# A change to a kernel

A Trainium2 kernel in raw Bass. Each change is traced through the code before it is run; then its result is given, and at the end why.

## The inputs

From the reference program:

~~~python
kernel_name = 'mk_decoder_postln_d2_seqx_r8_44b737'
~~~

The reference program's inputs, by name, type and shape:

~~~text
x: float32 [32, 64, 256]
ctx_1024: float32 [32, 64, 128]
mask_BxS2_bf1: bool [32, 64]
L0_attn_Wq: float32 [256, 256]
L0_attn_Wk: float32 [16, 256]
L0_attn_Wv: float32 [16, 256]
L0_attn_Wo: float32 [256, 256]
L0_xattn_Wq: float32 [256, 2048]
L0_xattn_Wk: float32 [128, 2048]
L0_xattn_Wv: float32 [128, 2048]
L0_xattn_Wo: float32 [2048, 256]
L0_xattn_gq: float32 [128]
L0_xattn_gk: float32 [128]
L0_ffn_w_gate: int8 [256, 1024]
L0_ffn_w_up: int8 [256, 1024]
L0_ffn_w_down: int8 [1024, 256]
L0_ffn_s_gate: float32 [1024]
L0_ffn_s_up: float32 [1024]
L0_ffn_s_down: float32 [256]
L1_attn_Wq_c: float32 [256, 64]
L1_attn_Wq_up: float32 [64, 2048]
L1_attn_Wk: float32 [256, 128]
L1_attn_Wv: float32 [256, 128]
L1_attn_W_comp: float32 [4096, 128]
L1_attn_q_norm_w: float32 [128]
L1_attn_k_norm_w: float32 [128]
L1_attn_sink: float32 [16]
L1_attn_Wg: float32 [4, 512, 256]
L1_attn_Wo: float32 [1024, 256]
L1_xattn_Wq: float32 [256, 2048]
L1_xattn_Wk: float32 [128, 1024]
L1_xattn_Wv: float32 [128, 1024]
L1_xattn_Wo: float32 [2048, 256]
L1_ffn_wq_gate: int32 [704, 256]
L1_ffn_s_gate: float32 [704]
L1_ffn_wq_up: int32 [704, 256]
L1_ffn_s_up: float32 [704]
L1_ffn_wq_down: int32 [256, 704]
L1_ffn_s_down: float32 [256]
~~~

## The kernel

This version passes the check below. Parts that the changes do not touch are left out, as marked.

~~~python
from contextlib import ExitStack
import concourse.bass as bass
from concourse import mybir
F32 = mybir.dt.float32
BF16 = mybir.dt.bfloat16
I32 = mybir.dt.int32
I8 = mybir.dt.int8
U8 = mybir.dt.uint8
ALU = mybir.AluOpType
ACT = mybir.ActivationFunctionType
AX = mybir.AxisListType
P = 128
B, T, D = 32, 64, 256
NT = B * T // P
NC = 4
CT = NT // NC
CN = CT * P
CB = CN // T
KD = D // P
H = 16
HD = 128
NU = H // 2
NB = 4
W1 = T + NB
# ... lines 25 to 46 left out
def build(nc, a, out):
    ctx = ExitStack()
    with ctx:
# ... lines 50 to 54 left out
        Xc = sb("Xc", [P, CT, D])
        XT = sb("XT", [P, KD, CN])
# ... lines 57 to 60 left out
        WL = sb("WL", [P, 8192])
        WU = sb("WU", [P, 8192])
        Eflat = sb("E", [P, 2 * 2 * CT * W1])
        PT = sb("PT", [P, 2 * CN])
        OT = sb("OT", [P, 2, 2 * CN])
        Y = sb("Y", [P, CT, D])
        ident = sb("ident", [P, P])
        identb = sb("identb", [P, P], BF16)
        causal = sb("causal", [P, T])
        causalb = sb("causalb", [P, 8, T], BF16)
# ... lines 71 to 76 left out
        ones = sb("ones", [P, P])
# ... lines 78 to 82 left out
        kwB = sb("kwB", [32, HD])
# ... lines 84 to 96 left out
        ckv = sb("ckv", [32, HD])
        ckt = sb("ckt", [32, HD])
        cks = sb("cks", [32, 4])
        eps5, eps6, eps6b = sb("eps5", [P, 1]), sb("eps6", [P, 1]), sb("eps6b", [P, 1])
        ps = ctx.enter_context(nc.psum_tensor("ps", [P, 8, CN], F32))
# ... lines 102 to 122 left out
        comp_w = view(R1, 3840, 16 * KD, HD)
# ... lines 124 to 143 left out
        q0T = view(WL, 0, 2, CN)
# ... lines 145 to 147 left out
        qT = view(WL, 0, H, CN)
        kT = view(WU, 0, H, CN)
        krms, krs = PT[:, 0:CN], PT[:, CN:2 * CN]
        SQ, KSQ = (OT[:, j, :].rearrange("p (s m) -> p s m", s=2) for j in range(2))
        qcT = view(WU, 0, CN)
        keysT = view(WU, 512, CB, W1)
# ... lines 154 to 156 left out
        l1t1, l1t2, l1k = (view(WU, 2080 + CN * j, CN) for j in range(3))
        q1T = view(WU, 0, 2, 2 * CN)
        e0 = view(WL, 2816, 2, CN)
# ... lines 160 to 162 left out
        d_x, d_const, d_a0, d_x0, d_x0o, d_f0 = (sem(n) for n in ("d_x", "d_const", "d_a0", "d_x0", "d_x0o", "d_f0"))
        d_l1, d_l1o, d_x1o, d_f1, d_ctx, d_ck, d_out = (
# ... lines 165 to 167 left out
        xc_ready, xt_psum, xt_ready = (sem(n) for n in ("xc_ready", "xt_psum", "xt_ready"))
        y_done, y_read, ln_var, ln_log, ln_std, ln_done = (sem(n) for n in ("y_done", "y_read", "ln_var", "ln_log", "ln_std", "ln_done"))
        fuse_mm, fuse_cp = sem("fuse_mm"), sem("fuse_cp")
        f0_cvt, f1_cvt = sem("f0_cvt"), sem("f1_cvt")
        class Unit:
            def __init__(s, n):
                s.q_mm, s.q_ready, s.s_done, s.s_free, s.sub, s.tanh, s.exp, s.cexp = (
                    sem(f"{n}_{w}") for w in ("q_mm", "q_ready", "s_done", "s_free", "sub", "tanh", "exp", "cexp"))
                s.p_ready, s.t_done, s.pt_ready, s.v_done, s.ot_ready, s.o_done = (
                    sem(f"{n}_{w}") for w in ("p_ready", "t_done", "pt_ready", "v_done", "ot_ready", "o_done"))
                s.ot_ready2 = sem(f"{n}_ot_ready2")
        U0, U1, U3, U4 = Unit("sa0"), Unit("xa0"), Unit("sa1"), Unit("xa1")
        a0_w, a0_mm, a0_q, a0_k, a0_v, a0_vbd, a0_kbd = (
            sem(f"a0_{w}") for w in ("w", "mm", "q", "k", "v", "vbd", "kbd"))
        x_qmm, x_kmm, x_qsq, x_qcp, x_ksq, x_ksum, x_kln, x_krs, x_krdy, x_qsum = (
# ... lines 183 to 193 left out
        def bank(i, n=CN):
            return ps[:, i, 0:n]
        def two(i):
            return ps[:, i:i + 2, :]
# ... lines 198 to 200 left out
        def _(sp):
# ... lines 202 to 239 left out
            def load_ctx(c):
                sp.dma_start(ctxT[:], a["ctxT"][:, bass.ts(c, CN)]).then_inc(d_ctx, 16)
# ... lines 242 to 254 left out
            with sp.Fori(0, NC) as c:
                sp.wait_ge(l_ckv, c + 1)
                for b in range(CB):
                    sp.dma_start(vals[T:W1, b, :], ckv[NB * b:NB * b + NB, :]).then_inc(d_ck, 16)
# ... lines 259 to 278 left out
        def _(g):
            order = Order(g, g_own)
            def fetch(L, c):
                if L == 0:
                    g.wait_ge(d_x, 32)
                else:
                    g.wait_ge(ln_done, c + (L - 1) * NC + 1)
                g.wait_ge(xt_psum, c + L * NC + 1)
                g.tensor_copy(Xc[:], X[:, bass.ts(c, CT), :]).then_inc(xc_ready, 1)
            g.memset(ones[:], 1.0).then_inc(const_g, 1)
# ... lines 289 to 291 left out
            with g.Fori(0, NC) as c:
                fetch(0, c)
                g.wait_ge(a0_k, c + 1)
                g.wait_ge(d_const, N_CONST)
                for b in range(CB):
# ... lines 297 to 305 stand in the diff
            with g.Fori(0, NC) as c:
                fetch(3, c)
# ... lines 308 to 340 stand in the diff
                pe.wait_ge(U.p_ready, n + 1)
                if u >= 1:
                    pe.wait_ge(U.ot_ready, n)
                    pe.wait_ge(U.ot_ready2, n)
                mm(ps[:, 4, 0:1], identb[:], identb[:, 0:1], start=True, stop=True)
# ... lines 346 to 352 left out
                last.then_inc(U.t_done, 1)
            def weigh(U, u, n, w, values=None):
                pe.wait_ge(U.pt_ready, n + 1)
# ... lines 356 to 366 left out
                last.then_inc(U.v_done, 1)
            def q_rms(n, k):
                pe.wait_ge(r_row, n + k * NC + 1)
                mm(ps[:, 4, 0:1], identb[:], identb[:, 0:1], start=True, stop=True)
                for t in range(CT):
                    last = pe.transpose(ps[:, 4, t * H:(t + 1) * H], rrow[:, t * P:(t + 1) * P], ident[0:H, 0:H])
                last.then_inc(r_T, 1)
                pe.wait_ge(r_rq, n + k * NC + 1)
            def project(U, L, c, u, n, wo):
                pe.wait_ge(U.ot_ready, n + 1)
                pe.wait_ge(U.ot_ready2, n + 1)
                if u == 0:
                    pe.wait_ge(y_read, c + L * NC + 1)
                for h in range(2):
                    for t in range(CT):
                        last = mm(Yp[:, t, :], OT[:, u % 2, h * CN + t * P:h * CN + (t + 1) * P], wo(2 * u + h),
                                  start=(u == 0 and h == 0 and t % 2 == 0), stop=(u == NU - 1 and h == 1),
                                  skip_group_check=True)
                last.then_inc(y_done if u == NU - 1 else U.o_done, 1)
            pe.wait_ge(const_v, 1)
            pe.wait_ge(const_g, 2)
# ... lines 388 to 395 stand in the diff
                        last = mm(bank((2, 0, 1)[i]), w, XT[:, k, :], start=k == 0, stop=k == 1)
                    last.then_inc(a0_mm, 1)
                for b in range(CB):
                    for j in range(2):
                        for k in range(KD):
                            last = mm(ps[64 * j:64 * j + 64, 4, b * 32 + 16 * j:b * 32 + 16 * j + 16],
                                      XT[:, k, b * T:(b + 1) * T], a0v_w[:, k, :], start=k == 0, stop=k == 1,
                                      skip_group_check=True)
                last.then_inc(a0_v, 1)
                def score0(u, n):
                    t, hf = u // 2, u % 2
# ... lines 407 to 424 stand in the diff
                def weigh0(u, n):
                    pe.wait_ge(U0.pt_ready, n + 1)
                    if u == 0:
                        pe.wait_ge(a0_vbd, c + 1)
                    for m in range(4):
                        for j in range(2):
                            last = mm(ps[32 * m:32 * m + 32, 5, j * T:(j + 1) * T], v0bd[:, 2 * (u // 2) + j, :],
                                      PT[:, m * P + j * T:m * P + (j + 1) * T], start=True, stop=True,
                                      skip_group_check=True)
                    last.then_inc(U0.v_done, 1)
                def project0(u, n):
                    t, hf = u // 2, u % 2
                    pe.wait_ge(U0.ot_ready, n + 1)
                    if u == 0:
                        pe.wait_ge(y_read, c + 1)
# ... lines 440 to 457 stand in the diff
                mm(bank(h % 2, D), x0_vT[:, h, :], x0_o[:, h, :], start=True, stop=True).then_inc(fuse_mm, 1)
# ... lines 459 to 470 stand in the diff
                    mm(bank(5), ones[:], KSQ[:, h % 2, :], start=True, stop=True).then_inc(x_ksum, 1)
                for h in range(H + 1):
                    if h < H:
                        if h >= 2:
                            pe.wait_ge(x_qcp, c * H + h - 1)
                            pe.wait_ge(x_qsq, c * H + h - 1)
# ... lines 477 to 495 stand in the diff
                        project(U1, 1, c, u - 2, n - 2, lambda h: xvo_w[:, h, :])
# ... lines 497 to 506 stand in the diff
                                pe.wait_ge(f_hid[i], c * nj + j - 1)
                            for s, w in ((0, wg), (2, wu)):
                                for k in range(KD):
                                    last = mm(ps[0:m, s + j % 2, :], w[:, k, j * P:j * P + m], XT[:, k, :],
                                              start=k == 0, stop=k == 1)
                            last.then_inc(f_mm[i], 1)
                        if j >= 1:
                            m = sizes[j - 1]
                            pe.wait_ge(f_hid[i], c * nj + j)
                            if j == 1:
                                pe.wait_ge(y_read, c + L * NC + 1)
                            for t in range(CT):
# ... lines 519 to 524 stand in the diff
            for h in range(H):
                if h >= 2:
                    pe.wait_ge(fuse_cp, H + h - 1)
                for k in range(KD):
                    last = mm(bank(h % 2, D), g_wgT[:, 2 * (h // 4) + k, (h % 4) * P:(h % 4 + 1) * P],
                              g_wo[:, 2 * (h // 4) + k, :], start=k == 0, stop=k == 1)
                last.then_inc(fuse_mm, 1)
# ... lines 532 to 538 stand in the diff
                for k in range(KD):
# ... lines 540 to 550 stand in the diff
                                  v1_w[:, k, :], start=k == 0, stop=k == 1, skip_group_check=True)
                last.then_inc(l_vmm, 1)
# ... lines 553 to 583 stand in the diff
                        project(U3, 3, c, u - 2, n - 2, lambda h: go_w[:, h, :])
# ... lines 585 to 590 stand in the diff
                    mm(ps[:, 0, k * P:(k + 1) * P], x1_qT[:, h, k * P:(k + 1) * P], x1_kT[:, h // 2, :],
                       start=True, stop=True, skip_group_check=True)
# ... lines 593 to 599 stand in the diff
                        pe.wait_ge(U4.q_ready, n)
                    for h in range(2):
                        for k in range(KD):
                            last = mm(bank(h), x1a_w[:, KD * (2 * u + h) + k, :], XT[:, k, :], start=k == 0, stop=k == 1)
                    last.then_inc(U4.q_mm, 1)
                query(0, c * NU)
                for u in range(NU + 2):
                    n = c * NU + u
                    if u < NU:
                        pe.wait_ge(U4.q_ready, n + 1)
                        score(U4, u, n, lambda h, b: q1T[:, u % 2, h * CN + b * T:h * CN + (b + 1) * T],
# ... lines 611 to 616 stand in the diff
                        weigh(U4, u - 1, n - 1, T)
                    if u >= 2:
                        project(U4, 4, c, u - 2, n - 2, lambda h: x1vo_w[:, h, :])
            pe.wait_ge(f1_cvt, 2)
            ffn(1, 5, FF1_SIZES, f1g_w, f1u_w, f1d_w)
# ... lines 622 to 630 stand in the diff
                act.wait_ge(ln_log, c + L * NC + 1)
                act_(rstd[:], std[:], ACT.Exp, scale=-0.5).then_inc(ln_std, 1)
            def unit_copy(U, u, n, w):
                act.wait_ge(U.t_done, n + 1)
                if u >= 1:
                    act.wait_ge(U.v_done, n)
                if w == T:
                    act_(PT[:, 0:CN].rearrange("p (h m) -> p h m", h=2), ps[:, 4:6, 0:2 * P], ACT.Copy).then_inc(U.pt_ready, 1)
                else:
                    act_(PT[0:w, :].rearrange("p (h m) -> p h m", h=2), ps[0:w, 4:6, :], ACT.Copy).then_inc(U.pt_ready, 1)
            def out_copy(U, u, n, per):
                act.wait_ge(U.v_done, n + 1)
                if u >= 2:
                    act.wait_ge(U.o_done, per)
                dst = OT[:, u % 2, :].rearrange("p (h g q m) -> p q h g m", h=2, g=2, q=2)[:, 1]
                act_(dst, ps[:, 5, :].rearrange("p (h g m) -> p h g m", h=2, g=2), ACT.Copy).then_inc(U.ot_ready2, 1)
            def q_rms(n, k, scale, bias):
                act_(rrow[:], ps[0:H, 4, :], ACT.Ln, scale=scale, bias=bias).then_inc(r_ln, 1)
# ... lines 649 to 656 stand in the diff
                for u in range(NU + 1):
                    n = c * NU + u
                    if u < NU:
                        act.wait_ge(U0.sub, n + 1)
                        act_(e0[:, u % 2, :], e0[:, u % 2, :], ACT.Exp, scale=0.25).then_inc(U0.exp, 1)
                    if u >= 1:
                        act.wait_ge(U0.t_done, n)
# ... lines 664 to 686 stand in the diff
                            act.wait_ge(x_krs, c * H + h - 1)
                        act_(krms, bank(5), ACT.Ln, scale=1.0 / HD, bias=eps5[:, 0:1]).then_inc(x_kln, 1)
                        act.wait_ge(x_kln, c * H + h)
# ... lines 690 to 697 stand in the diff
                        act.wait_ge(U1.sub, n + 1)
                        act_(E64[:, u % 2], E64[:, u % 2], ACT.Exp, scale=HD ** -0.5).then_inc(U1.exp, 1)
                    if u >= 1:
                        unit_copy(U1, u - 1, n - 1, T)
                        out_copy(U1, u - 1, n - 1, c * (NU - 1) + u - 2)
# ... lines 703 to 737 stand in the diff
                        act.wait_ge(l_qsum, c * H + h - 1)
                    act_(SQ[:, h % 2, :], bank(h % 4), ACT.Square).then_inc(l_qsq, 1)
# ... lines 740 to 745 stand in the diff
                        act.wait_ge(U3.s_free, n + 1)
                        act_(E[:, u % 2, :, :, 0:T], E[:, u % 2, :, :, 0:T], ACT.Tanh, scale=1.0 / 50.0).then_inc(U3.tanh, 1)
                        act.wait_ge(U3.tanh, n + 1)
                        for h in range(2):
                            act_(E[:, u % 2, h, :, 0:T], E[:, u % 2, h, :, 0:T], ACT.Exp, scale=50.0,
# ... lines 751 to 756 stand in the diff
                ln_sqrt(3, c)
            for h in range(H):
                act.wait_ge(fuse_mm, 2 * H + h + 1)
# ... lines 760 to 766 stand in the diff
                        act.wait_ge(U4.s_done, n - 1)
                    act_(q1T[:, u % 2, :].rearrange("p (h m) -> p h m", h=2), two(0), ACT.Copy).then_inc(U4.q_ready, 1)
                q_copy(0, c * NU)
                for u in range(NU + 1):
                    n = c * NU + u
                    if u < NU:
                        act.wait_ge(U4.s_free, n + 1)
# ... lines 774 to 779 stand in the diff
                        out_copy(U4, u - 1, n - 1, c * (NU - 1) + u - 2)
                ln_sqrt(4, c)
            ffn(1, 5, FF1_SIZES, sg1)
        @block.vector
        def _(v):
            order = Order(v, v_own)
            tt, ts_, red = v.tensor_tensor, v.tensor_scalar, v.tensor_reduce
            def layer_norm(L, c, scale_row=None):
                v.wait_ge(y_done, c + L * NC + 1)
                if scale_row is None:
                    tt(Y[:], Yp, X[:, bass.ts(c, CT), :], ALU.add).then_inc(y_read, 1)
                else:
                    tt(Y[:], Yp, scale_row.unsqueeze(1).broadcast_to([P, CT, D]), ALU.mult).then_inc(y_read, 1)
                v.wait_ge(y_read, c + L * NC + 2)
# ... lines 794 to 801 left out
                v.wait_ge(ln_std, c + L * NC + 1)
# ... lines 803 to 807 left out
                v.wait_ge(ln_done, c + L * NC + 1)
# ... lines 809 to 811 left out
            def out_copy(U, u, n, per):
                v.wait_ge(U.v_done, n + 1)
                if u >= 2:
                    v.wait_ge(U.o_done, per)
                dst = OT[:, u % 2, :].rearrange("p (h g q m) -> p q h g m", h=2, g=2, q=2)[:, 0]
                v.tensor_copy(dst, ps[:, 4, :].rearrange("p (h g m) -> p h g m", h=2, g=2)).then_inc(U.ot_ready, 1)
# ... lines 818 to 828 left out
            v.tensor_copy(causalb[:], causal[:].unsqueeze(1).broadcast_to([P, 8, T])).then_inc(const_v, 1)
# ... lines 830 to 834 left out
            tt(a0q_w[:, 0:KD, :], a0q_w[:, 0:KD, :], a0q_w[:, KD:2 * KD, :], ALU.add).then_inc(a0_w, 1)
            with v.Fori(0, NC) as c:
                order.enter(c, 1 + NU * 3 + LN_N)
                v.wait_ge(a0_mm, c * 3 + 3)
                v.tensor_copy(k0T, bank(1)).then_inc(a0_k, 1)
                v.wait_ge(a0_v, c + 1)
                for j in range(2):
                    cp = v.tensor_copy(v0bd[64 * j:64 * j + 64, :, 16 * j:16 * j + 16],
                                       ps[64 * j:64 * j + 64, 4, 0:CB * 32].rearrange("p (b n) -> p b n", n=32)[:, :, 16 * j:16 * j + 16])
# ... lines 844 to 859 stand in the diff
                    tt(e, e, b8(rs[:]), ALU.mult).then_inc(U0.p_ready, 1)
                    if u >= 1:
                        v.wait_ge(U0.v_done, n)
                        if u >= 3:
                            v.wait_ge(U0.o_done, c * (NU - 1) + u - 2)
                        v.tensor_copy(OT[:, (u - 1) % 2, 0:P], ps[:, 5, 0:P]).then_inc(U0.ot_ready, 1)
                v.wait_ge(U0.v_done, c * NU + NU)
                v.wait_ge(U0.o_done, c * (NU - 1) + NU - 2)
# ... lines 868 to 875 stand in the diff
                if u >= 2:
                    v.wait_ge(U.t_done, n - 1)
                tt(e, s, bc(mx[:]), ALU.subtract).then_inc(U.s_free, 1)
                if scale is not None:
                    v.wait_ge(U.s_free, n + 1)
                    tt(e, e, scale, ALU.mult).then_inc(U.sub, 1)
            def softmax_back(U, u, n, any_=None):
                e = E64[:, u % 2]
                v.wait_ge(U.exp, n + 1)
                order.then(red(sm[:].rearrange("p (h t) -> p h t", h=2), e, AX.X, ALU.add))
                order.then(v.reciprocal(rs[:], sm[:]))
                if any_ is not None:
                    order.then(tt(rs[:].rearrange("p (h t) -> p h t", h=2), rs[:].rearrange("p (h t) -> p h t", h=2),
                                  any_, ALU.mult))
                tt(e, e, bc(rs[:]), ALU.mult).then_inc(U.p_ready, 1)
            def rq_copy(n, k):
                v.wait_ge(r_T, n + k * NC + 1)
                v.tensor_copy(rq[:].rearrange("p t h -> p (t h)"), ps[:, 4, 0:CT * H]).then_inc(r_rq, 1)
                v.wait_ge(r_rq, n + k * NC + 1)
            def rq_of(u, w):
                return rq[:, :, 2 * u:2 * u + 2].rearrange("p t h -> p h t").unsqueeze(3).broadcast_to([P, 2, CT, w])
            with v.Fori(0, NC) as c:
                order.enter(c, NU * 3 + LN_N)
                for h in range(H + 1):
                    if h < H:
                        v.wait_ge(x_qsq, c * H + h + 1)
                        v.tensor_copy(qT[:, h, :], bank(h % 2)).then_inc(x_qcp, 1)
                    if h >= 1:
                        v.wait_ge(x_krs, c * H + h)
                        v.scalar_tensor_tensor(out=kT[:, h - 1, :], in0=bank(2 + (h - 1) % 2), scalar=gqk_c, in1=krs,
                                               op0=ALU.mult, op1=ALU.mult).then_inc(x_krdy, 1)
                rq_copy(c, 0)
# ... lines 908 to 914 stand in the diff
                layer_norm(1, c)
            order.leave(NC)
            def ffn(i, L, sizes, su, row):
                nj = len(sizes)
                with v.Fori(0, NC) as c:
                    order.enter(c, 1 + LN_N)
                    for j, m in enumerate(sizes):
                        v.wait_ge(f_silu[i], c * nj + j + 1)
                        if j >= 2:
                            v.wait_ge(f_down[i], c * (nj - 1) + j - 1)
                        v.scalar_tensor_tensor(out=hidT[0:m, j % 2, :], in0=ps[0:m, 2 + j % 2, :], scalar=su[0:m, j:j + 1],
                                               in1=silu_b[0:m, j % 2, :], op0=ALU.mult, op1=ALU.mult).then_inc(f_hid[i], 1)
# ... lines 927 to 930 left out
            with v.Fori(0, NC) as c:
                order.enter(c, 4 + NU * 12 + LN_N)
                cosb = cos1[:].unsqueeze(1).broadcast_to([64, CB, T])
                sinb = sin1[:].unsqueeze(1).broadcast_to([64, CB, T])
                r3 = lambda x: x.rearrange("p (b t) -> p b t", t=T)
                v.wait_ge(l_ksq, c + 1)
                order.then(tt(r3(l1t1[0:64, :]), r3(ps[0:64, 0, :]), cosb, ALU.mult))
                order.then(tt(r3(l1t2[0:32, :]), r3(ps[32:64, 0, :]), sinb[32:64], ALU.mult))
# ... lines 939 to 952 stand in the diff
                    if h >= 2:
                        v.wait_ge(l_qrdy, c * H + h - 1)
                    v.wait_ge(l_qsq, c * H + h + 1)
                    i = h % 4
                    tt(r3(qT[0:64, h, :]), r3(ps[0:64, i, :]), cosb, ALU.mult)
                    tt(r3(SQr[h % 2][0:32, :]), r3(ps[32:64, i, :]), sinb[32:64], ALU.mult)
                    tt(r3(SQr[h % 2][32:64, :]), r3(ps[0:32, i, :]), sinb[0:32], ALU.mult).then_inc(l_qhalf, 1)
                rq_copy(c, 1)
# ... lines 961 to 967 stand in the diff
                            v.wait_ge(U3.t_done, n - 1)
                        tt(e, s, rq_of(u, W1), ALU.mult).then_inc(U3.s_free, 1)
                        v.wait_ge(U3.s_free, n + 1)
                        for h in range(2):
                            order.then(tt(cb[:, h, :, 0:NB], e[:, h, :, T:W1],
                                          blockmask[:].unsqueeze(1).broadcast_to([P, CT, NB]), ALU.add))
                        order.then(v.tensor_copy(cb[:, :, :, NB:NB + 1].rearrange("p h t k -> p h (t k)"),
                                                 sinkB[:, 2 * u:2 * u + 2].unsqueeze(2).broadcast_to([P, 2, CT])))
                        order.then(red(mx[:].rearrange("p (h t) -> p h t", h=2), cb[:], AX.X, ALU.max))
                        tt(cb[:], cb[:], bc(mx[:], NB + 1), ALU.subtract).then_inc(U3.sub, 1)
                        v.wait_ge(U3.exp, 2 * n + 2)
# ... lines 979 to 985 left out
                        v.wait_ge(U3.cexp, n + 1)
                        order.then(red(mx[:].rearrange("p (h t) -> p h t", h=2), cb[:], AX.X, ALU.add))
                        order.then(v.reciprocal(sm[:], mx[:]))
                        tt(e[:, :, :, T:W1], cb[:, :, :, 0:NB], bc(sm[:], NB), ALU.mult).then_inc(U3.p_ready, 1)
# ... lines 990 to 1031 left out
def layouts(i):
# ... lines 1033 to 1037 left out
    qT, kT = g["L0_attn_Wq"].T, g["L0_attn_Wk"].T
# ... lines 1039 to 1079 left out
~~~

## The check

Each version is built for the chip and then run in the instruction-level simulator with its race detector on. The run must end, and the outputs must be finite and agree with the reference within bounds. A version can fail by a data race, a semaphore race, a deadlock, NaN or inf, wrong values, a read of memory that it has not written, or a refusal by the build. The simulator fills memory that was never written with NaN and refuses most reads of bytes that still belong to an earlier tile.

## Change 1, to the kernel above

~~~diff
--- before.py
+++ after.py
@@ -297,9 +297,10 @@
                     g.tensor_tensor(kbd[:, b, :].rearrange("p (h k) -> p h k", k=T),
                                     k0T[:, b * T:(b + 1) * T].unsqueeze(1).broadcast_to([P, 8, T]),
                                     headmask[:].unsqueeze(2).broadcast_to([P, 8, T]), ALU.mult).then_inc(a0_kbd, 1)
+            fetch(1, 0)
             g.wait_ge(d_f0, 48)
             g.tensor_copy(R2[:, 2080:8224], raw0.bitcast(I8)).then_inc(f0_cvt, 1)
-            with g.Fori(0, NC) as c:
+            with g.Fori(1, NC) as c:
                 fetch(1, c)
             with g.Fori(0, NC) as c:
                 fetch(2, c)
@@ -308,33 +309,36 @@
                 for h in range(H):
                     g.wait_ge(l_qhalf, c * H + h + 1)
                     g.tensor_tensor(qT[0:64, h, :], qT[0:64, h, :], SQr[h % 2][0:64, :], ALU.add).then_inc(l_qrdy, 1)
+            fetch(4, 0)
             g.wait_ge(y_done, 4 * NC)
             g.wait_ge(d_f1, 64)
             g.tensor_scalar(R1[:, 0:4096], raw1[:, 0:4096], -128.0, None, ALU.add).then_inc(f1_cvt, 1)
             g.tensor_scalar(R1[0:64, 4096:4352], raw1[0:64, 4096:4352], -128.0, None, ALU.add).then_inc(f1_cvt, 1)
-            with g.Fori(0, NC) as c:
+            with g.Fori(1, NC) as c:
                 fetch(4, c)
             with g.Fori(0, NC) as c:
                 fetch(5, c)
         @block.tensor
         def _(pe):
             mm = pe.matmul
-            def transposes(L, c):
+            def transposes(L, c, b=0):
                 pe.wait_ge(xc_ready, c + L * NC + 1)
                 for k in range(KD):
                     for t in range(CT):
-                        last = pe.transpose(ps[:, k, t * P:(t + 1) * P], Xc[:, t, k * P:(k + 1) * P], ident[:])
+                        last = pe.transpose(ps[:, b + k, t * P:(t + 1) * P], Xc[:, t, k * P:(k + 1) * P], ident[:])
                 last.then_inc(xt_psum, 1)
-                pe.wait_ge(xt_ready, c + L * NC + 1)
-            def score(U, u, n, lhs, rhs, w, mask=None):
-                if u >= 1:
+            def score(U, u, n, lhs, rhs, w, mask=None, deep=False):
+                s = 2 - 2 * (u % 2) if deep else 2
+                if deep and u >= 2:
+                    pe.wait_ge(U.s_free, n - 1)
+                if not deep and u >= 1:
                     pe.wait_ge(U.s_free, n)
                 for h in range(2):
                     if mask is not None:
-                        mm(ps[:, 2 + h, 0:CT * T], identb[:], mask, start=True, stop=False, skip_group_check=True)
+                        mm(ps[:, s + h, 0:CT * T], identb[:], mask, start=True, stop=False, skip_group_check=True)
                     for b in range(CB):
                         r, t = 64 * (b % 2), b // 2
-                        last = mm(ps[r:r + 64, 2 + h, t * w:(t + 1) * w], lhs(h, b), rhs(h, b),
+                        last = mm(ps[r:r + 64, s + h, t * w:(t + 1) * w], lhs(h, b), rhs(h, b),
                                   start=mask is None, stop=True, skip_group_check=True)
                 last.then_inc(U.s_done, 1)
             def turn(U, u, n, w):
@@ -388,8 +392,9 @@
             pe.wait_ge(d_const, N_CONST)
             pe.wait_ge(d_a0, 96)
             pe.wait_ge(a0_w, 1)
+            transposes(0, 0)
             with pe.Fori(0, NC) as c:
-                transposes(0, c)
+                pe.wait_ge(xt_ready, c + 1)
                 for i in range(3):
                     for k in range(KD):
                         w = a0q_w[:, k, i * P:(i + 1) * P] if i < 2 else a0k_w[:, k, :]
@@ -407,18 +412,16 @@
                     if u == 0:
                         pe.wait_ge(a0_q, c * 2 + 2)
                         pe.wait_ge(a0_kbd, c * CB + CB)
-                    if u >= 1:
-                        pe.wait_ge(U0.sub, n)
-                    mm(bank(2), identb[:], causalb[:].rearrange("p h k -> p (h k)"), start=True, stop=False,
+                    if u >= 2:
+                        pe.wait_ge(U0.sub, n - 1)
+                    mm(bank(2 + u % 2), identb[:], causalb[:].rearrange("p h k -> p (h k)"), start=True, stop=False,
                        skip_group_check=True)
                     for j in range(2):
-                        last = mm(ps[64 * j:64 * j + 64, 2, :], q0T[:, hf, t * P + 64 * j:t * P + 64 * j + 64],
+                        last = mm(ps[64 * j:64 * j + 64, 2 + u % 2, :], q0T[:, hf, t * P + 64 * j:t * P + 64 * j + 64],
                                   kbd[:, 2 * t + j, :], start=False, stop=True, skip_group_check=True)
                     last.then_inc(U0.s_done, 1)
                 def turn0(u, n):
                     pe.wait_ge(U0.p_ready, n + 1)
-                    if u >= 1:
-                        pe.wait_ge(U0.ot_ready, n)
                     for m in range(4):
                         last = pe.transpose(ps[:, 4, m * P:(m + 1) * P], e0[:, u % 2, m * P:(m + 1) * P], ident[:])
                     last.then_inc(U0.t_done, 1)
@@ -440,18 +443,21 @@
                     last = mm(Yp[:, t, :], OT[:, u % 2, 0:P], a0o_w[:, hf, :], start=(hf == 0 and t % 2 == 0),
                               stop=hf == 1, skip_group_check=True)
                     last.then_inc(y_done if u == NU - 1 else U0.o_done, 1)
-                for u in range(NU + 2):
+                score0(0, c * NU)
+                pe.wait_ge(a0_vbd, c + 1)
+                for u in range(NU):
                     n = c * NU + u
-                    if u < NU:
-                        score0(u, n)
-                    if u == 0:
-                        pe.wait_ge(a0_vbd, c + 1)
-                    if 1 <= u <= NU:
-                        turn0(u - 1, n - 1)
-                        weigh0(u - 1, n - 1)
-                    if u >= 2:
-                        project0(u - 2, n - 2)
+                    if u < NU - 1:
+                        score0(u + 1, n + 1)
+                    turn0(u, n)
+                    if u == NU - 1:
+                        transposes(0, c + 1)
+                    if u >= 1:
+                        project0(u - 1, n - 1)
+                    weigh0(u, n)
+                project0(NU - 1, c * NU + NU - 1)
             pe.wait_ge(d_x0o, 32)
+            pe.wait_ge(xt_ready, NC + 1)
             for h in range(H):
                 if h >= 2:
                     pe.wait_ge(fuse_cp, h - 1)
@@ -459,12 +465,13 @@
             pe.wait_ge(fuse_cp, H)
             pe.wait_ge(d_x0, 32)
             with pe.Fori(0, NC) as c:
-                transposes(1, c)
+                pe.wait_ge(xt_ready, c + NC + 1)
                 pe.wait_ge(d_ctx, c * 32 + 32)
-                def sums(h):
+                def q_sums(h):
                     pe.wait_ge(x_qsq, c * H + h + 1)
                     mm(ps[0:H, 4, :], onehot[:, h, :], SQ[:, h % 2, :], start=h == 0, stop=h == H - 1,
                        skip_group_check=True).then_inc(x_qsum, 1)
+                def k_sums(h):
                     pe.wait_ge(x_ksq, c * H + h + 1)
                     if h >= 1:
                         pe.wait_ge(x_kln, c * H + h)
@@ -477,19 +484,25 @@
                         for k in range(KD):
                             last = mm(bank(h % 2), xq_w[:, k, h * HD:(h + 1) * HD], XT[:, k, :], start=k == 0, stop=k == 1)
                         last.then_inc(x_qmm, 1)
+                    if h >= 1:
+                        k_sums(h - 1)
+                    if h < H:
                         if h >= 2:
                             pe.wait_ge(x_krdy, c * H + h - 1)
                         mm(bank(2 + h % 2), xk_w[:, h * HD:(h + 1) * HD], ctxT[:], start=True, stop=True).then_inc(x_kmm, 1)
                     if h >= 1:
-                        sums(h - 1)
+                        q_sums(h - 1)
+                pe.wait_ge(x_qcp, c * H + H)
+                transposes(1, c + 1)
                 pe.wait_ge(x_krdy, c * H + H)
-                pe.wait_ge(x_qcp, c * H + H)
-                q_rms(c, 0)
                 for u in range(NU + 2):
                     n = c * NU + u
+                    if u == 1:
+                        q_rms(c, 0)
+                        pe.wait_ge(xt_ready, c + NC + 2)
                     if u < NU:
                         score(U1, u, n, lambda h, b: qT[:, 2 * u + h, b * T:(b + 1) * T],
-                              lambda h, b: kT[:, 2 * u + h, b * T:(b + 1) * T], T)
+                              lambda h, b: kT[:, 2 * u + h, b * T:(b + 1) * T], T, deep=True)
                     if 1 <= u <= NU:
                         turn(U1, u - 1, n - 1, T)
                     if u >= 2:
@@ -497,10 +510,12 @@
                     if 1 <= u <= NU:
                         weigh(U1, u - 1, n - 1, T)
             def ffn(i, L, sizes, wg, wu, wd):
-                with pe.Fori(0, NC) as c:
-                    transposes(L, c)
-                    nj = len(sizes)
+                nj = len(sizes)
+                def chunk(c, more):
+                    pe.wait_ge(xt_ready, c + L * NC + 1)
                     for j in range(nj + 1):
+                        if j == nj and more:
+                            transposes(L, c + 1, 4)
                         if j < nj:
                             m = sizes[j]
                             if j >= 2:
@@ -519,6 +534,11 @@
                                 last = mm(Yp[:, t, :], hidT[0:m, (j - 1) % 2, t * P:(t + 1) * P], wd[0:m, j - 1, :],
                                           start=(j == 1 and t % 2 == 0), stop=j == nj, skip_group_check=True)
                             last.then_inc(y_done if j == nj else f_down[i], 1)
+                whole = NC if L == 2 else NC - 1
+                with pe.Fori(0, whole) as c:
+                    chunk(c, True)
+                if whole < NC:
+                    chunk(NC - 1, False)
             pe.wait_ge(f0_cvt, 1)
             ffn(0, 2, [P] * FF0, f0g_w, f0u_w, f0d_w)
             pe.wait_ge(d_l1o, 32)
@@ -532,7 +552,7 @@
             pe.wait_ge(fuse_cp, 2 * H)
             pe.wait_ge(d_l1, 16 * 5)
             with pe.Fori(0, NC) as c:
-                transposes(3, c)
+                pe.wait_ge(xt_ready, c + 3 * NC + 1)
                 for k in range(KD):
                     last = mm(ps[0:64, 2, :], cq_w[:, k, :], XT[:, k, :], start=k == 0, stop=k == 1)
                 last.then_inc(l_qcmm, 1)
@@ -540,11 +560,6 @@
                     last = mm(bank(0), k1_w[:, k, :], XT[:, k, :], start=k == 0, stop=k == 1)
                     if k == 1:
                         last.then_inc(l_kmm, 1)
-                for m in range(16):
-                    for k in range(KD):
-                        last = mm(ps[0:32, 3, 0:HD], XT[:, k, m:CN:16], comp_w[:, KD * m + k, :],
-                                  start=(m == 0 and k == 0), stop=(m == 15 and k == 1))
-                last.then_inc(l_ckmm, 1)
                 for b in range(CB):
                     for k in range(KD):
                         last = mm(ps[0:64, 4 + b // 4, (b % 4) * P:(b % 4 + 1) * P], XT[:, k, b * T:(b + 1) * T],
@@ -553,31 +568,44 @@
                 pe.wait_ge(l_ksq, c + 1)
                 pe.wait_ge(l_qc, c + 1)
                 mm(bank(2), ones[:], l1k[:, :], start=True, stop=True).then_inc(l_ksum, 1)
-                pe.wait_ge(l_ckv, c + 1)
-                mm(ps[:, 3, 0:1], ident[:], ones[:, 0:1], start=True, stop=True)
-                pe.transpose(ps[:, 3, 0:32], ckv[:], ident[0:32, 0:32]).then_inc(l_ckT, 1)
-                pe.wait_ge(l_keys, 2 * c + 2)
+                for m in range(16):
+                    for k in range(KD):
+                        last = mm(ps[0:32, 3, 0:HD], XT[:, k, m:CN:16], comp_w[:, KD * m + k, :],
+                                  start=(m == 0 and k == 0), stop=(m == 15 and k == 1))
+                last.then_inc(l_ckmm, 1)
                 pe.wait_ge(l_v, c + 1)
-                pe.wait_ge(d_ck, 16 * CB * c + 16 * CB)
+                pe.wait_ge(l_keys, 2 * c + 1)
                 def qsums(h):
                     pe.wait_ge(l_qsq, c * H + h + 1)
                     mm(ps[0:H, 4, :], onehot[:, h, :], SQ[:, h % 2, :], start=h == 0, stop=h == H - 1,
                        skip_group_check=True).then_inc(l_qsum, 1)
                 for h in range(H + 1):
                     if h < H:
+                        if h == 2:
+                            pe.wait_ge(l_ckv, c + 1)
+                            mm(ps[:, 3, 0:1], ident[:], ones[:, 0:1], start=True, stop=True)
+                            pe.transpose(ps[:, 3, 0:32], ckv[:], ident[0:32, 0:32]).then_inc(l_ckT, 1)
+                        if h == 3:
+                            pe.wait_ge(l_keys, 2 * c + 2)
                         if h >= 4:
                             pe.wait_ge(l_qhalf, c * H + h - 3)
                             pe.wait_ge(l_qrest, c * H + h - 3)
                         mm(bank(h % 4), up_w[0:64, h, :], qcT[0:64, :], start=True, stop=True).then_inc(l_qmm, 1)
                     if h >= 1:
                         qsums(h - 1)
+                pe.wait_ge(l_qhalf, c * H + H - 2)
+                pe.wait_ge(l_qrest, c * H + H - 2)
+                transposes(3, c + 1)
                 pe.wait_ge(l_qrdy, c * H + H)
                 pe.wait_ge(l_qrest, c * H + H)
-                q_rms(c, 1)
                 for u in range(NU + 2):
                     n = c * NU + u
+                    if u == 1:
+                        q_rms(c, 1)
+                        pe.wait_ge(xt_ready, c + 3 * NC + 2)
+                        pe.wait_ge(d_ck, 16 * CB * c + 16 * CB)
                     if u < NU:
-                        score(U3, u, n, lambda h, b: qT[:, 2 * u + h, b * T:(b + 1) * T], lambda h, b: keysT[:, b, :], W1)
+                        score(U3, u, n, lambda h, b: qT[:, 2 * u + h, b * T:(b + 1) * T], lambda h, b: keysT[:, b, :], W1, deep=True)
                     if 1 <= u <= NU:
                         turn(U3, u - 1, n - 1, W1)
                     if u >= 2:
@@ -585,6 +613,7 @@
                     if 1 <= u <= NU:
                         weigh(U3, u - 1, n - 1, W1, lambda b: vals[0:W1, b, :])
             pe.wait_ge(d_x1o, 64)
+            pe.wait_ge(xt_ready, 4 * NC + 1)
             for h in range(H):
                 pe.wait_ge(fuse_cp, 2 * H + h)
                 for k in range(KD):
@@ -593,7 +622,7 @@
                 mm(ps[:, 1, 0:D], x1_vT[:, h // 2, :], x1_o[:, h, :], start=True, stop=True).then_inc(fuse_mm, 1)
             pe.wait_ge(fuse_cp, 3 * H)
             with pe.Fori(0, NC) as c:
-                transposes(4, c)
+                pe.wait_ge(xt_ready, c + 4 * NC + 1)
                 pe.wait_ge(d_ctx, c * 32 + 32 * NC + 32)
                 def query(u, n):
                     if u >= 1:
@@ -611,6 +640,8 @@
                               lambda h, b: ctxT[:, b * T:(b + 1) * T], T, mask=vmaskb[:, bass.ts(c, CT), :])
                     if 1 <= u <= NU:
                         turn(U4, u - 1, n - 1, T)
+                    if u == NU:
+                        transposes(4, c + 1)
                     if u < NU - 1:
                         query(u + 1, n + 1)
                     if 1 <= u <= NU:
@@ -622,9 +653,9 @@
         @block.scalar
         def _(act):
             act_ = act.activation
-            def xt_copy(L, c):
+            def xt_copy(L, c, b=0):
                 act.wait_ge(xt_psum, c + L * NC + 2)
-                act_(XT[:], two(0), ACT.Copy).then_inc(xt_ready, 1)
+                act_(XT[:], two(b), ACT.Copy).then_inc(xt_ready, 1)
             def ln_sqrt(L, c):
                 act.wait_ge(ln_var, c + L * NC + 1)
                 act_(std[:], mv[:, :, 1], ACT.Ln).then_inc(ln_log, 1)
@@ -649,8 +680,9 @@
                 act.wait_ge(r_ln, n + k * NC + 1)
                 act_(rrow[:], rrow[:], ACT.Exp, scale=-0.5).then_inc(r_row, 1)
             act.wait_ge(const_v, 1)
+            act.preload_act_table_set("natural_log_exp_and_others")
+            xt_copy(0, 0)
             with act.Fori(0, NC) as c:
-                xt_copy(0, c)
                 for i in range(2):
                     act.wait_ge(a0_mm, c * 3 + i + 1)
                     act_(q0T[:, i, :], bank((2, 0)[i]), ACT.Copy).then_inc(a0_q, 1)
@@ -664,23 +696,18 @@
                         if u >= 2:
                             act.wait_ge(U0.v_done, n - 1)
                         act_(PT[:, 0:CN], bank(4), ACT.Copy).then_inc(U0.pt_ready, 1)
+                xt_copy(0, c + 1)
                 ln_sqrt(0, c)
-            act.preload_act_table_set("natural_log_exp_and_others")
             for h in range(H):
                 act.wait_ge(fuse_mm, h + 1)
                 act_(xvo_w[:, h, :], bank(h % 2, D), ACT.Copy).then_inc(fuse_cp, 1)
             with act.Fori(0, NC) as c:
-                xt_copy(1, c)
                 for h in range(H + 1):
                     if h < H:
                         act.wait_ge(x_qmm, c * H + h + 1)
                         if h >= 2:
                             act.wait_ge(x_qsum, c * H + h - 1)
                         act_(SQ[:, h % 2, :], bank(h % 2), ACT.Square).then_inc(x_qsq, 1)
-                        act.wait_ge(x_kmm, c * H + h + 1)
-                        if h >= 2:
-                            act.wait_ge(x_ksum, c * H + h - 1)
-                        act_(KSQ[:, h % 2, :], bank(2 + h % 2), ACT.Square).then_inc(x_ksq, 1)
                     if h >= 1:
                         act.wait_ge(x_ksum, c * H + h)
                         if h >= 2:
@@ -690,8 +717,14 @@
                         if h >= 2:
                             act.wait_ge(x_krdy, c * H + h - 1)
                         act_(krs, krms, ACT.Exp, scale=-0.5).then_inc(x_krs, 1)
+                    if h < H:
+                        act.wait_ge(x_kmm, c * H + h + 1)
+                        if h >= 2:
+                            act.wait_ge(x_ksum, c * H + h - 1)
+                        act_(KSQ[:, h % 2, :], bank(2 + h % 2), ACT.Square).then_inc(x_ksq, 1)
                 act.wait_ge(x_qsum, c * H + H)
                 q_rms(c, 0, 1.0 / HD, eps5[0:H, 0:1])
+                xt_copy(1, c + 1)
                 for u in range(NU + 1):
                     n = c * NU + u
                     if u < NU:
@@ -703,35 +736,41 @@
                 ln_sqrt(1, c)
             def ffn(i, L, sizes, sg):
                 nj = len(sizes)
-                with act.Fori(0, NC) as c:
-                    xt_copy(L, c)
+                def chunk(c, more):
                     for j, m in enumerate(sizes):
                         act.wait_ge(f_mm[i], c * nj + j + 1)
                         if j >= 2:
                             act.wait_ge(f_hid[i], c * nj + j - 1)
                         act_(silu_b[0:m, j % 2, :], ps[0:m, j % 2, :], ACT.Silu, scale=sg[0:m, j:j + 1]).then_inc(f_silu[i], 1)
+                    if more:
+                        xt_copy(L, c + 1, 4)
+                    act.preload_act_table_set("natural_log_exp_and_others")
                     ln_sqrt(L, c)
+                whole = NC if L == 2 else NC - 1
+                with act.Fori(0, whole) as c:
+                    chunk(c, True)
+                if whole < NC:
+                    chunk(NC - 1, False)
             ffn(0, 2, [P] * FF0, sg0)
             for h in range(H):
                 act.wait_ge(fuse_mm, H + h + 1)
                 act_(go_w[:, h, :], bank(h % 2, D), ACT.Copy).then_inc(fuse_cp, 1)
             act_(sinkexp[:], sinkexp[:], ACT.Exp).then_inc(const_a, 1)
             with act.Fori(0, NC) as c:
-                xt_copy(3, c)
                 act.wait_ge(l_qcmm, c + 1)
                 act_(qcT[0:64, :], ps[0:64, 2, :], ACT.Copy).then_inc(l_qc, 1)
                 act.wait_ge(l_kmm, c + 1)
                 act_(l1k, bank(0), ACT.Square).then_inc(l_ksq, 1)
+                act.wait_ge(l_ksum, c + 1)
+                act_(l1k, bank(2), ACT.Ln, scale=1.0 / HD, bias=eps6[:, 0:1]).then_inc(l_kln, 1)
+                act.wait_ge(l_kln, c + 1)
+                act_(l1k, l1k, ACT.Exp, scale=-0.5).then_inc(l_krs, 1)
                 act.wait_ge(l_ckmm, c + 1)
                 act_(ckt[:], ps[0:32, 3, 0:HD], ACT.Square, accum_out=cks[:, 0:1]).then_inc(l_ckss, 1)
                 act.wait_ge(l_ckss, c + 1)
                 act_(cks[:, 1:2], cks[:, 0:1], ACT.Ln, scale=1.0 / HD, bias=eps6[0:32, 0:1]).then_inc(l_ckln, 1)
                 act.wait_ge(l_ckln, c + 1)
                 act_(cks[:, 2:3], cks[:, 1:2], ACT.Exp, scale=-0.5).then_inc(l_ckrs, 1)
-                act.wait_ge(l_ksum, c + 1)
-                act_(l1k, bank(2), ACT.Ln, scale=1.0 / HD, bias=eps6[:, 0:1]).then_inc(l_kln, 1)
-                act.wait_ge(l_kln, c + 1)
-                act_(l1k, l1k, ACT.Exp, scale=-0.5).then_inc(l_krs, 1)
                 for h in range(H):
                     act.wait_ge(l_qmm, c * H + h + 1)
                     if h >= 2:
@@ -740,6 +779,7 @@
                     act_(qT[64:P, h, :], ps[64:P, h % 4, :], ACT.Copy).then_inc(l_qrest, 1)
                 act.wait_ge(l_qsum, c * H + H)
                 q_rms(c, 1, 1.0, eps6b[0:H, 0:1])
+                xt_copy(3, c + 1)
                 for u in range(NU + 1):
                     n = c * NU + u
                     if u < NU:
@@ -751,6 +791,8 @@
                                  bias=sinkneg[:, 2 * u + h:2 * u + h + 1]).then_inc(U3.exp, 1)
                         act.wait_ge(U3.sub, n + 1)
                         act_(cb[:], cb[:], ACT.Exp).then_inc(U3.cexp, 1)
+                    if u == NU:
+                        act.preload_act_table_set("natural_log_exp_and_others")
                     if u >= 1:
                         unit_copy(U3, u - 1, n - 1, W1)
                         out_copy(U3, u - 1, n - 1, c * (NU - 1) + u - 2)
@@ -760,7 +802,6 @@
                 act_(x1a_w[:, KD * h:KD * h + KD, :], ps[:, 0, 0:D].rearrange("p (k m) -> p k m", k=KD), ACT.Copy).then_inc(a_own, 1)
                 act_(x1vo_w[:, h, :], ps[:, 1, 0:D], ACT.Copy).then_inc(fuse_cp, 1)
             with act.Fori(0, NC) as c:
-                xt_copy(4, c)
                 def q_copy(u, n):
                     act.wait_ge(U4.q_mm, n + 1)
                     if u >= 2:
@@ -774,6 +815,8 @@
                         act_(E64[:, u % 2], E64[:, u % 2], ACT.Exp, scale=HD ** -0.5).then_inc(U4.exp, 1)
                     if u >= 1:
                         unit_copy(U4, u - 1, n - 1, T)
+                    if u == NU:
+                        xt_copy(4, c + 1)
                     if u < NU - 1:
                         q_copy(u + 1, n + 1)
                     if u >= 1:
@@ -844,16 +887,23 @@
                     if j == 0:
                         order.then(cp)
                 cp.then_inc(a0_vbd, 1)
-                for u in range(NU):
-                    n = c * NU + u
+                def front0(u, n):
                     e = e0[:, u % 2, :].rearrange("p (h k) -> p h k", k=T)
-                    s = bank(2).rearrange("p (h k) -> p h k", k=T)
-                    b8 = lambda x: x.unsqueeze(2).broadcast_to([P, 8, T])
+                    s = bank(2 + u % 2).rearrange("p (h k) -> p h k", k=T)
                     v.wait_ge(U0.s_done, n + 1)
+                    if u >= 1:
+                        v.wait_ge(U0.sub, n)
                     order.then(red(mx[:], s, AX.X, ALU.max))
                     if u >= 2:
                         v.wait_ge(U0.t_done, n - 1)
                     tt(e, s, b8(mx[:]), ALU.subtract).then_inc(U0.sub, 1)
+                b8 = lambda x: x.unsqueeze(2).broadcast_to([P, 8, T])
+                front0(0, c * NU)
+                for u in range(NU):
+                    n = c * NU + u
+                    if u < NU - 1:
+                        front0(u + 1, n + 1)
+                    e = e0[:, u % 2, :].rearrange("p (h k) -> p h k", k=T)
                     v.wait_ge(U0.exp, n + 1)
                     order.then(red(sm[:], e, AX.X, ALU.add))
                     order.then(v.reciprocal(rs[:], sm[:]))
@@ -868,8 +918,9 @@
                 v.tensor_copy(OT[:, (NU - 1) % 2, 0:P], ps[:, 5, 0:P]).then_inc(U0.ot_ready, 1)
                 layer_norm(0, c)
             order.leave(NC)
-            def softmax_front(U, u, n, scale=None):
-                s = ps[:, 2:4, 0:CT * T].rearrange("p h (t k) -> p h t k", k=T)
+            def softmax_front(U, u, n, scale=None, deep=False):
+                b = 2 - 2 * (u % 2) if deep else 2
+                s = ps[:, b:b + 2, 0:CT * T].rearrange("p h (t k) -> p h t k", k=T)
                 e = E64[:, u % 2]
                 v.wait_ge(U.s_done, n + 1)
                 order.then(red(mx[:].rearrange("p (h t) -> p h t", h=2), s, AX.X, ALU.max))
@@ -908,7 +959,7 @@
                 for u in range(NU + 1):
                     n = c * NU + u
                     if u < NU:
-                        softmax_front(U1, u, n, rq_of(u, T))
+                        softmax_front(U1, u, n, rq_of(u, T), deep=True)
                         softmax_back(U1, u, n)
                     if u >= 1:
                         out_copy(U1, u - 1, n - 1, c * (NU - 1) + u - 2)
@@ -939,14 +990,14 @@
                 order.then(tt(r3(l1t2[32:64, :]), r3(ps[0:32, 0, :]), sinb[0:32], ALU.mult))
                 v.tensor_copy(l1t1[64:P, :], ps[64:P, 0, :])
                 order.then(tt(l1t1[0:64, :], l1t1[0:64, :], l1t2[0:64, :], ALU.add))
-                v.wait_ge(l_ckrs, c + 1)
-                v.scalar_tensor_tensor(out=ckv[:], in0=ps[0:32, 3, 0:HD], scalar=cks[:, 2:3], in1=kwB[:],
-                                       op0=ALU.mult, op1=ALU.mult).then_inc(l_ckv, 1)
                 v.wait_ge(l_vmm, c + 1)
                 v.tensor_copy(vals[0:T, :, :], ps[0:T, 4:6, :].rearrange("p q (b n) -> p (q b) n", n=HD)).then_inc(l_v, 1)
                 v.wait_ge(l_krs, c + 1)
                 v.scalar_tensor_tensor(out=keysT[:, :, 0:T], in0=r3(l1t1), scalar=qkw_c, in1=r3(l1k),
                                        op0=ALU.mult, op1=ALU.mult).then_inc(l_keys, 1)
+                v.wait_ge(l_ckrs, c + 1)
+                v.scalar_tensor_tensor(out=ckv[:], in0=ps[0:32, 3, 0:HD], scalar=cks[:, 2:3], in1=kwB[:],
+                                       op0=ALU.mult, op1=ALU.mult).then_inc(l_ckv, 1)
                 v.wait_ge(l_ckT, c + 1)
                 ts_(keysT[:, :, T:W1], ps[:, 3, 0:32].rearrange("p (b n) -> p b n", n=NB), qw_c, None, ALU.mult).then_inc(l_keys, 1)
                 for h in range(H):
@@ -961,7 +1012,7 @@
                 for u in range(NU + 1):
                     n = c * NU + u
                     if u < NU:
-                        s = ps[:, 2:4, 0:CT * W1].rearrange("p h (t k) -> p h t k", k=W1)
+                        s = ps[:, 2 - 2 * (u % 2):4 - 2 * (u % 2), 0:CT * W1].rearrange("p h (t k) -> p h t k", k=W1)
                         e, sw = E[:, u % 2], E[:, u % 2, :, :, 0:T]
                         v.wait_ge(U3.s_done, n + 1)
                         if u >= 2:
~~~

### Trace

1. Hunks in order.
 - g: `fetch(1, 0)` and `fetch(4, 0)` are hoisted above the conversions, and their loops start at 1.
 - pe `transposes` gains a base bank and loses its `xt_ready` wait. `score` gains `deep` (banks 2,3 for even u, 0,1 for odd).
 - pe layer 0: score banks 2/3 alternate, `turn0` loses `ot_ready`, units are re-pipelined, and the next chunk is transposed early.
 - pe layer 1: `sums` is split, transposes come early, `q_rms` moves to u==1.
 - pe ffn: `chunk`, with transposes into banks 4,5. Layer 3: compression matmuls move, the ckv transpose moves to h==2, `d_ck` moves to u==1, scores are deep. Layer 4: transposes at u==NU.
 - act: `xt_copy` moves to match, Ln/Exp are reordered, table preloads are added.
 - v: `front0` runs one unit ahead, U1/U3 read banks by parity, ckv comes after keys.

2. Counters of the prefetch. `fetch(0,0)` waits `xt_psum` >= 1 and `xt_copy(0,0)` waits >= 2, so one increment comes from elsewhere. Transpose number k (from 0) therefore leaves k+2. `transposes(0, c+1)` for c=0..3 covers numbers 1..4, and number 4 is layer 1's chunk 0. Layer 1 gives 5..8, ffn 0 gives 9..12, layer 3 gives 13..16, layer 4 gives 17..20. ffn 1 with `whole = 3` gives 21..23 and `chunk(NC - 1, False)` adds none. With number 0 that is 24 transposes for 24 fetches. Act has the same list.

3. Could the prefetch deadlock on g? Number 4 waits `xc_ready` >= 5 from `fetch(1, 0)`, which needs `ln_done` >= 1 (layer 0 chunk 0 finished) and now stands before `g.wait_ge(d_f0, 48)`. Number 8 needs `fetch(2,0)`: `ln_done` >= 5, layer 1 chunk 0. Number 16 needs `fetch(4, 0)`, placed before `y_done >= 4*NC`, which that very chunk must still produce. The hoist closes that cycle. Number 13 needs `fetch(3,1)`, after g's 16 adds. These need `l_qhalf` 16, whose inputs PE issued before `transposes(3, c+1)`. Most of the remaining fetches sit behind finished layers. What the unprinted sp lines wait for before `d_f0` and `d_f1` is not shown.

4. Layer 0 banks. The early transposes write banks 0,1 at u=7. Bank 0's q copy ended by `a0_q >= 2c+2`; bank 1's by `a0_kbd`, which follows `a0_k`. XT's readers are earlier on PE, and `xt_psum` precedes the overwrite. Score 0 goes to bank 2 after `a0_q`; score 1 to bank 3, whose previous reader (u=7) finished before `p_ready`; score 2 waits `U0.sub >= n-1`, front 0. The next chunk's first projection into bank 2 follows turn 7, hence every sub.

5. `turn0` without `ot_ready`: is its bank still being read? It writes bank 4 only, read by act's PT copy, and `weigh0(u-1)` already waited `pt_ready`. Bank 5 is rewritten by `weigh0(u)`, which follows `project0(u-1)` with `pe.wait_ge(U0.ot_ready, n + 1)`, v's copy of the earlier output.

6. Layer 0 cycle check, middle trip u=3. PE: score 4, turn 3, project 2, weigh 3. V: front 4, back 3, then `v_done` for weigh 2, `o_done` c*7+1 (project 0), copy 2. Act: exp 3, PT copy 2; exp 3 needs front 3, which v ran in trip 2. Turn 3 needs back 3, project 2 needs copy 2, weigh 3 needs PT copy 3 after exp 4, and front 4 is already issued. Last trip: u=7 has no front, and act copies PT 7 at its u=8 before `xt_copy`. It drains.

7. v scratch in layer 0. `mx` is rewritten by `front0(u+1)` after `v.wait_ge(U0.sub, n)`. `e0[u%2]` waits `t_done` >= n-1, turn u-2. Three `order.then` per unit remain, plus one for `cp`, matching `1 + NU * 3 + LN_N`. `rs` is rewritten only after the ordered reduction.

8. After layer 0, the fusion writes banks 0,1; `pe.wait_ge(xt_ready, NC + 1)` comes first.

9. Layer 1 heads, h=1: PE q mm 1, k_sums 0 (`x_ksq` 1), k mm 1, q_sums 0. Act: SQ 1, `x_ksum` 1, Ln, Exp, then `x_kmm` 2, KSQ 1. h=2: k_sums 1 needs `x_ksq` 2 and `x_kln` 1, both there; k mm 2 needs `x_krdy` 1, from krs 1. Act's SQ 2 needs `x_qsum` 1, issued at h=1. At h=16, k_sums 15 and q_sums 15 run and act's `x_ksum` 16 follows. Bank 5 is protected by `x_kln`. No cycle.

10. Layer 1 transposes on banks 0,1 follow `x_qcp` 16 and the last `x_qsq`. Score 0 uses banks 2,3 after `x_krdy` 16. Score 1 uses banks 0,1 after `xt_ready >= c+NC+2`. `q_rms` at u==1 touches bank 4 before turn 0, and v's `rq_copy` only needs `r_T`. Act issues `q_rms` before `xt_copy`, so `r_row` arrives.

11. Deep scores no longer imply the previous `s_free`. Is `mx` overwritten early? U1 passes a scale, so `v.wait_ge(U.s_free, n + 1)` follows the subtract; U3 has its own `s_free` wait, then later ordered uses. Bank reuse at u=2 waits `s_free` >= n-1, exactly unit 0. V's bank formula 2-2*(u%2) equals PE's.

12. ffn: banks 4,5 carry the transposes; hidden products use 0..3. Layer 1's readers of 4,5 ended before project 7 (`ot_ready`, `ot_ready2`). XT is overwritten after every gate/up matmul. Layer 3's v matmuls into 4,5 follow `xt_ready`.

13. Layer 3 bank 3: comp matmuls, act's Square, v's ckv (`l_ckv`), then at h==2 the transpose, then `l_keys >= 2c+2` at h==3 before head 3. Bank 2 at h=2: the ksum read ended before `l_krs`, which `l_keys >= 2c+1` covers, keys now coming first. Bank 0 likewise. V waits `l_ckT` before any `l_qhalf`; PE heads 0..3 need no `l_qhalf`, so no cycle.

14. Is `vals` read before its DMA? Score 0 reads `keysT`, complete at h==3; `weigh` first runs at u=1 after the `d_ck` wait. `ckv` is rewritten next chunk, after PE passed `d_ck`. Transposes into 0,1 wait heads 0..13 (`l_qhalf`, `l_qrest` >= 14), the last in those banks being 12 and 13. The x1 fusion waits `xt_ready >= 4*NC+1`.

15. Layer 4: at u=8 the last query's banks 0,1 were copied before score 7 (`q_ready`). Act's `unit_copy` 7 needs turn 7 and weigh 6, both before the transposes. Good.

16. Preloads name the set holding exp and ln; silu and tanh need other sets. The Trainium skill's ScalarE page says the back end puts a load before activations needing one, so a preload costs time only.

17. Weighing: no fault was found. The riskiest new access is the odd deep score into banks 0,1 while XT's prefetch is in them, closed by `pe.wait_ge(xt_ready, c + NC + 2)` and its layer 3 twin. Unprinted sp waits leave some doubt. The forecast is a pass.

Verdict before the run: it passes the check (chance of passing: 82 in 100).

### Result

The version failed with a data race.

~~~text
RaceCondition: Single-core race (core 0)
WRITE(WU) without proper synchronization with prior op READ(WU) which is Pool instruction #48, but this WRITE is only synchronized with Pool instructions through #47.
Prior Instruction I-234 :  PL TensorCopy wait:S[d_f0]>=48 out=[dt.float32@R2_set+2080:[[8224, 128], [1, 6144]]] in=[dt.int8@WU_set+24576:[[32768, 128], [1, 6144]]]  update:S[f0_cvt]++1
Current Instruction I-4281 : DVE TensorScalarPtr wait:S[x_krs]>=R[DVE_tmp_4270] out=[dt.float32@WU_set+6144:[[8192, 128], [1, 512]]] in=[dt.float32@ps_set+1024:[[4096, 128], [1, 512]], dt.float32@cols_set+2:[[40, 128], [1, 1]], dt.float32@PT_set+512:[[1024, 128], [1, 512]]] op0=AluOpType.mult reverse0=False op1=AluOpType.mult reverse1=False apply_transpose=False is_tensor_scalar_addr=False is_scalar_tensor_tensor=True is_tensor_tensor_scan=False negate_second_output=False  update:S[x_krdy]++1
~~~

## Trying a fix

DVE I-4281, the `scalar_tensor_tensor` into `kT`, writes WU from float 6144, head 12. Pool I-234, instruction #48, reads WU from byte 24576, also float 6144: the copy of `raw0`. Those 6144 bytes span heads 12 to 14. DVE is ordered only through Pool #47. Formerly every `fetch(1, c)` followed this copy, so layer 1's first `xc_ready` proved it finished. The hoisted `fetch(1, 0)` removes that proof. A repair must order layer 1's first write of those WU bytes after `f0_cvt`; a DVE wait before its loop does so and keeps the hoist. `fetch(4, 0)` drops the same proof for the reads of `raw1`; its place is left out, so an overlap is only possible. PE can wait for both `f1_cvt` increments before layer 4.

~~~diff
--- before.py
+++ after.py
@@ -622,4 +622,5 @@
                 mm(ps[:, 1, 0:D], x1_vT[:, h // 2, :], x1_o[:, h, :], start=True, stop=True).then_inc(fuse_mm, 1)
             pe.wait_ge(fuse_cp, 3 * H)
+            pe.wait_ge(f1_cvt, 2)
             with pe.Fori(0, NC) as c:
                 pe.wait_ge(xt_ready, c + 4 * NC + 1)
@@ -946,4 +947,5 @@
             def rq_of(u, w):
                 return rq[:, :, 2 * u:2 * u + 2].rearrange("p t h -> p h t").unsqueeze(3).broadcast_to([P, 2, CT, w])
+            v.wait_ge(f0_cvt, 1)
             with v.Fori(0, NC) as c:
                 order.enter(c, NU * 3 + LN_N)
~~~

Waiting for `f0_cvt` places every layer 1 `kT` write after the Pool copy, and the early `fetch(1, 0)` stays. Neither wait should close a cycle: the old order already required both conversions before layers 1 and 4, and the hoisted fetches need only earlier layers. The counts 1 and 2 match the printed increments. The chief risk is a further fault in the reordered layers that this early race hid; a pass is more likely than not. Chance of passing: 73 in 100.

The patched version passed the check.

The run confirms that the patched version, not run on a chip, passes the check. The DVE wait cures the printed race and keeps both hoists. It orders more than needed: it also holds the `qT` copies and `kT` heads 0 to 11, giving up their overlap with the copy; a wait at h = 13 would do. The PE wait guesses at the left-out place of `raw1` and was not tested alone, so its need is not proven.

## Why change 1 failed

The message gives the rule: a write must be synchronized with the prior read of its bytes. A signal on Pool covers only what stands before it there. The old chain ran from `xc_ready` through the transposes, `xt_ready`, the layer 1 matmuls and `x_krs` to Vector. A chip can be harmed too: engines run independently, as the Trainium skill's overview says, and a late conversion would read keys as weight bytes. How often is not known.

The trace in hindsight. Step 3 visited the right hoist but asked only "Could the prefetch deadlock on g?". It did not ask what the old position of `fetch(1, c)` had ordered.

The printed code showed the missing edge: the conversion reads `raw0`, no printed Vector or PE wait on `f0_cvt` precedes layer 1, and PE's `pe.wait_ge(f0_cvt, 1)` comes only before `ffn(0, ...)`. The line `g.wait_ge(d_f0, 48)` shows that the read may be late. The view line of `raw0` is not printed, so its overlap with `kT` was a suspicion to weigh, which the message confirmed. Steps 9 and 10 checked layer 1 banks and semaphores but not the WU bytes under `kT`.

Step 17 named the deep score as the riskiest access; the missing Pool edge was riskier. The similar hoist of `fetch(4, 0)` deserved the same question. The patched version keeps it and adds a wait on PE.

To carry over. When a signalling instruction is hoisted above another on the same engine, list what the other one reads and writes, and check that later writers of any of those bytes, and later readers of the bytes it writes, on other engines are still ordered after it, not only that no deadlock arises.
